# A change to a kernel

A Trainium2 kernel in raw Bass. Each change is traced through the code before it is run; then its result is given, and at the end why.

## The inputs

From the reference program:

~~~python
kernel_name = 'mk_adaln_d1_jaxref_r8_7783b9'
~~~

The reference program's inputs, by name, type and shape:

~~~text
L0_attn_x: float32 [4, 1024, 128]
L0_attn_Wqkv: float32 [128, 384]
L0_attn_Wproj: float32 [128, 128]
L0_attn_bproj: float32 [128]
L0_attn_alpha: float32 [16]
L0_attn_beta: float32 [16]
L0_attn_gamma: float32 [16]
L0_attn_A: float32 [4, 16, 16]
L0_attn_Wphi1: float32 [4, 16, 8]
L0_attn_bphi1: float32 [4, 8]
L0_attn_Wphi2: float32 [4, 8, 2]
L0_attn_bphi2: float32 [4, 2]
L0_attn_Wpsi1: float32 [4, 16, 16]
L0_attn_bpsi1: float32 [4, 16]
L0_attn_ln_g: float32 [4, 16]
L0_attn_ln_b: float32 [4, 16]
L0_attn_Wpsi2: float32 [4, 16, 2]
L0_attn_bpsi2: float32 [4, 2]
L0_attn_mixing: float32 [4]
L0_attn_temp_scale: float32 []
L0_ffn_W_in: float32 [128, 128]
L0_ffn_b_in: float32 [128]
L0_ffn_W_gate: float32 [128, 8]
L0_ffn_b_gate: float32 [8]
L0_ffn_W1: float32 [8, 128, 512]
L0_ffn_b1: float32 [8, 512]
L0_ffn_W2: float32 [8, 512, 128]
L0_ffn_b2: float32 [8, 128]
L0_ffn_W_out: float32 [128, 128]
L0_ffn_b_out: float32 [128]
L0_c: float32 [4, 128]
L0_wmod: float32 [128, 768]
~~~

## The kernel

This version passes the check below. Parts that the changes do not touch are left out, as marked.

~~~python
from contextlib import ExitStack
import concourse.bass as bass
from concourse import mybir
F32 = mybir.dt.float32
F32R = mybir.dt.float32r
ACT = mybir.ActivationFunctionType
ALU = mybir.AluOpType
X = mybir.AxisListType.X
P = 128
B, N, C = 4, 1024, 128
H, HD = 16, 8
T = 4
KI, KH, KO = 16, 8, 2
E, DM = 8, 512
NT = N // P
GH = 4
NG = H // GH
NI = B * NG
PARTS = 3 * HD
ROWS = PARTS + 2
HALF = 512
CH = DM // P
# ... lines 23 to 25 left out
UNITS = 16
# ... lines 27 to 34 left out
    back = [next(d for d in range(1, STEPS) if order[(s - d) % STEPS] == order[s]) for s in range(STEPS)]
    return order, back
# ... lines 37 to 43 stand in the diff
    def did(self, ins):
        ins.then_inc(self.sem, 1)
        self.n += 1
    def value(self):
        return self.n if self.base is None else self.base + self.n
    def wait(self):
        self.eng.wait_ge(self.sem, self.value())
    def link(self, ins):
        self.did(ins)
        self.wait()
    def enter(self, index, per):
        self.outer = (self.base, self.n)
        start = self.n if self.base is None else self.base + self.n
        self.base, self.n, self.per = index * per + start, 0, per
    def leave(self, times):
        assert self.n == self.per, (self.n, self.per)
        base, n = self.outer
        self.base, self.n = base, n + times * self.per
def build(nc, a, out):
    with ExitStack() as ctx:
        def sb(name, shape, dt=F32):
            return ctx.enter_context(nc.sbuf_tensor(name, shape, dt))
        sems = {}
        def sig(name):
            if name not in sems:
                sems[name] = ctx.enter_context(nc.semaphore(name))
            return sems[name]
        ps = ctx.enter_context(nc.psum_tensor("ps", [P, 8, HALF], F32))
        q_dram = nc.dram_tensor("q_dram", [B * H, ROWS, N], F32)
# ... lines 73 to 78 stand in the diff
        wmod = sb("wmod", [P, 6 * C]); cmod = sb("cmod", [B, C])
        b1rows = sb("b1rows", [E * CH, P]); b2 = sb("b2", [E, C])
        bproj_bc = sb("bproj_bc", [P, C]); bout_bc = sb("bout_bc", [P, C])
        bin_col = sb("bin_col", [P, 1]); bgate_bc = sb("bgate_bc", [P, E])
# ... lines 83 to 86 left out
        MB = B * H
        bphi2_bc = sb("bphi2_bc", [MB, HD]); bpsi1_bc = sb("bpsi1_bc", [MB, T * KI])
        lng_bc = sb("lng_bc", [MB, T * KI]); lnb_bc = sb("lnb_bc", [MB, T * KI])
# ... lines 90 to 102 stand in the diff
        xn = sb("xn", [P, NT, C]); hT = sb("hT", [P, N])
        hsum = sb("hsum", [P, 2 * B]); hmean = sb("hmean", [P, B])
        qk_hi = sb("qk_hi", [P, 2, N], F32R); qk_lo = sb("qk_lo", [P, 2, N], F32R)
        qkm = sb("qkm", [B, 2, C]); qk = sb("qk", [MB, KI]); qkT = sb("qkT", [KI, MB])
# ... lines 107 to 110 left out
        Q = [sb(f"Q{i}", [P, N], F32R) for i in range(2)]
        K = [sb(f"K{i}", [P, GH, N], F32R) for i in range(2)]
        V = [sb(f"V{i}", [P, NT, GH, 32]) for i in range(2)]
# ... lines 114 to 136 stand in the diff
            return (2, 3, 7)[B_BANK[s]]
        def a_bank(s, ffn):
            return s % 2 if ffn else (0, 1, 5)[A_BANK[s]]
        def tiles(i):
            return ps[:, i, :].rearrange("p (t c) -> p t c", c=P)
# ... lines 142 to 145 left out
        row = lambda v, n: v.partition_broadcast(n)
# ... lines 147 to 177 left out
        def _(sp):
            def load_group(it, p):
                for j in range(GH):
                    head = it * GH + j
# ... lines 182 to 189 stand in the diff
                    sp.dma_start(Q[p][PARTS + part:P:32, HALF * half:HALF * (half + 1)].rearrange(
                        "j (t n) -> j t n", n=P).bitcast(F32), mrows[16 * part:16 * part + 16, :]).then_inc(sig("max_rows"), 16)
            def store_heads(it, half):
                sp.wait_ge(sig("o_moved"), it * 2 + half + 2)
# ... lines 194 to 219 stand in the diff
            for dst, src in loads[:2]:
                sp.dma_start(dst, src).then_inc(sig("mod_loaded"), 16)
            for b in range(B):
                sp.dma_start(x_all[:, b * NT:(b + 1) * NT, :], a["L0_attn_x"][b].rearrange("(t p) c -> p t c", p=P)).then_inc(sig(f"x_loaded{b}"), 16)
# ... lines 224 to 232 stand in the diff
            load_expert(0, 0)
            with sp.Fori(0, B) as b:
                for r in range(2):
                    dram = (q_dram, k_dram)[r][:, :, :].rearrange("(b h) r n -> b h r n", h=H)[b]
                    sp.wait_ge(sig("lo_ready"), b * 4 + 3 + r + 1)
                    for part, src in enumerate(((qk_hi, qk_hi, qk_lo), (qk_hi, qk_lo, qk_hi))[r]):
                        sp.dma_start(dram[:, HD * part:HD * (part + 1), :], src[:, r, :].bitcast(F32)).then_inc(sig("qk_stored"), 16)
# ... lines 240 to 244 left out
            sp.wait_ge(sig("qk_stored"), B * 6 * 16 + 1)
            sp.wait_ge(sig("qk_zero"), 4)
            sp.wait_ge(sig("rows_stored"), 64)
            load_group(0, 0)
            sp.wait_ge(sig("fac_ready"), 1)
            sp.dma_start(fac_dram[:, :], fac[:, :]).then_inc(sig("fac_stored"), 16)
            sp.wait_ge(sig("fac_stored"), 16)
# ... lines 252 to 272 stand in the diff
            sp.wait_ge(sig("w_loaded0"), 32 * (NI + 1))
            sp.wait_ge(sig("qk_loaded"), 128 * (NI + 1))
            sp.wait_ge(sig("max_rows"), 32 * (2 * NI + 1))
        @block.tensor
        def _(pe):
            mm = nc.tensor.matmul
            def a_back(s, ffn):
                return 2 if ffn else A_BACK[s]
            def score_max(a_i, to, p):
                nt, mh, j = a_i // 8, a_i // 4 % 2, a_i % 4
                mm(bank(to), Q[p][:, P * nt:P * (nt + 1)], K[p][:, j, HALF * mh:HALF * (mh + 1)],
                   start=True, stop=True).then_inc(sig("max_scores"), 1)
# ... lines 285 to 305 stand in the diff
                    pe.wait_ge(sig("exps"), it * STEPS + 4 * (v + 1) + CREDIT["exps"])
                    if v == 0:
                        pe.wait_ge(sig("v_staged"), it + 1)
                    if mt == 0:
                        pe.wait_ge(sig("o_moved"), it * 2 + half + 1)
                    for j in range(GH):
                        m = mm(ps[32 * j:32 * j + 32, 4, :], V[p][:, mt, j, :], probs[:, 4 * (mt % 2) + j, :],
                               start=(mt == 0), stop=(mt == NT - 1), tile_position=(0, 32 * j))
                    m.then_inc(sig("pv_done"), 1)
                for s in range(STEPS):
                    if s == LAG:
                        pe.wait_ge(sig("qk_loaded"), it * 128 + 256)
                    pe.wait_ge(sig("maxed"), it * STEPS + AHEAD + s + 1 - a_back(s, ffn))
                    score_max((s - LAG) % STEPS, a_bank(s, ffn), p if s < LAG else 1 - p)
                    half, mt, j = s // 32, s % 32 // 4, s % 4
                    if s % 32 == 0:
                        pe.wait_ge(sig("max_rows"), it * 64 + 32 * half + 32)
                    pe.wait_ge(sig("exps"), it * STEPS + s + 1 - B_BACK[s] + CREDIT["exps"])
                    if s == TURN[0] + 4:
                        pe.wait_ge(sig("max_moved"), it * 2 + 2)
                    if s == TURN[1] + 4:
                        pe.wait_ge(sig("max_moved"), it * 2 + 3)
# ... lines 328 to 334 stand in the diff
                        expert_down(s // 4 - 1, fi)
                    if s in TURN:
                        last = max(i for i in range(s) if B_BANK[i] == 2)
                        pe.wait_ge(sig("exps"), it * STEPS + last + 1 + CREDIT["exps"])
                        move_max(it * 2 + 1 + TURN.index(s), None)
                if ffn:
                    expert_down(UNITS - 1, fi)
                pv(2 * NT - 1)
            def post(b):
                pe.wait_ge(sig("o_normed"), b + 1)
                for t in range(NT):
                    m = mm(ps[:, 4 + t // 4, P * (t % 4):P * (t % 4 + 1)], oc[:, P * t:P * (t + 1)], wproj_g[:, b, :], start=True, stop=True)
                    if t % 4 == 3:
                        m.then_inc(sig("proj_done"), 1)
                for t in range(NT):
                    pe.wait_ge(sig("h2_normed"), b * NT + t + 1)
# ... lines 351 to 353 left out
                for f in range(2):
                    pe.wait_ge(sig("h2_modded"), b * 2 + f + 1)
# ... lines 356 to 381 stand in the diff
                pe.wait_ge(sig("y_ready"), b * 2 + 2)
            pe.wait_ge(sig("ident"), 2)
            pe.wait_ge(sig("mod_loaded"), 32)
            nc.tensor.transpose(ps[:, 0, 0:B], cmod[:, :], ident[0:B, 0:B]).then_inc(sig("c_turned"), 1)
# ... lines 386 to 392 left out
            pe.wait_ge(sig("loaded"), 16 * len(loads[2:]))
            nc.tensor.transpose(ps[:, 4, 0:E * CH], b1rows[:, :], ident[0:E * CH, 0:E * CH]).then_inc(sig("b1_turned"), 1)
            pe.wait_ge(sig("b1_ready"), 1)
            with pe.Fori(0, B) as b:
                for t in range(NT):
                    pe.wait_ge(sig("x_normed"), b * NT + t + 1)
                    m = nc.tensor.transpose(ps[:, t // 4, P * (t % 4):P * (t % 4 + 1)], xn[:, t, :], ident[:, :])
                    if t % 4 == 3:
                        m.then_inc(sig("x_turned"), 1)
                pe.wait_ge(sig("lo_ready"), b * 4 + 1)
                pe.wait_ge(sig("v_kept"), b * 2 + 1)
                for f in range(2):
                    pe.wait_ge(sig("h_ready"), b * 2 + f + 1)
                    for r in range(2):
                        mm(bank(2 + 2 * r + f), wqkv[:, C * r:C * (r + 1)], hT[:, HALF * f:HALF * (f + 1)], start=True, stop=True).then_inc(sig("qk_done"), 1)
# ... lines 408 to 418 left out
            nc.tensor.transpose(ps[0:KI, 1, 0:MB], qk[:, :], ident[0:MB, 0:MB]).then_inc(sig("ka_pe"), 1)
            pe.wait_ge(sig("ka_sb"), 1)
            mm(ps[0:T * KI, 0, 0:MB], ka_a[:, :, :].rearrange("d t e -> d (t e)"), qkT[:, :], start=True, stop=True).then_inc(sig("ka_pe"), 1)
            pe.wait_ge(sig("lo_ready"), 4 * B + 1)
            mm(ps[0:T * KH, 2, 0:MB], ka_phi1[:, :, :].rearrange("d t e -> d (t e)"), qkT[:, :], start=True, stop=True).then_inc(sig("ka_pe"), 1)
            pe.wait_ge(sig("blocks_loaded"), 16 * len(blocks))
            pe.wait_ge(sig("ka_sb"), 2)
            mm(ps[0:MB, 3, 0:T * KI], axT[:, :], ka_psi1[:, :], start=True, stop=True).then_inc(sig("ka_pe"), 1)
            pe.wait_ge(sig("ka_phi"), 1)
            mm(ps[0:MB, 4, 0:HD], phiT[:, :], ka_phi2[:, :], start=True, stop=True).then_inc(sig("ka_pe"), 1)
            pe.wait_ge(sig("ka_gelu"), 1)
            nc.tensor.transpose(ps[0:T * KI, 5, 0:MB], psi[:, :, :].rearrange("m t g -> m (t g)"), ident[0:MB, 0:MB]).then_inc(sig("ka_pe"), 1)
            pe.wait_ge(sig("v_kept"), 2 * B + 1)
            pe.wait_ge(sig("ka_sb"), 3)
            mm(ps[0:MB, 6, 0:HD], psiT[:, :], ka_psi2[:, :], start=True, stop=True).then_inc(sig("ka_pe"), 1)
# ... lines 434 to 444 left out
            with pe.Fori(1, B) as b:
                with pe.Fori(0, NG // 2) as gp:
                    for p in range(2):
                        main(b * NG + gp * 2 + p, p, True, b * NG + gp * 2 + p - NG)
                finish(b - 1)
                post(b)
# ... lines 451 to 471 stand in the diff
                        act.wait_ge(sig("pv_done"), it * 16 + s // 4 + 1)
# ... lines 473 to 479 stand in the diff
                act.wait_ge(sig("h2_turned"), b * 2 + 2)
                for f in range(2):
# ... lines 482 to 501 stand in the diff
            act.wait_ge(sig("var1"), B * NT)
            act_fn(std[:, :], mv[:, :, 1], ACT.Sqrt, bias=eps_col[:, 0:1]).then_inc(sig("std1"), 1)
            act.wait_ge(sig("b1_ready"), 1)
            with act.Fori(0, B) as b:
                for f in range(2):
                    act.wait_ge(sig("x_turned"), b * 2 + f + 2)
                    act_fn(hT[:, HALF * f:HALF * (f + 1)], bank(f), ACT.Identity, scale=mod_col[:, 1, bass.ds(b, 1)], bias=mod_col[:, 0, bass.ds(b, 1)],
                           accum_out=hsum[:, bass.ds(b * 2 + f, 1)]).then_inc(sig("h_ready"), 1)
                act.wait_ge(sig("qk_stored"), b * 96 + 1)
                for f in range(2):
                    for r in range(2):
                        act.wait_ge(sig("qk_done"), b * 4 + 2 * f + r + 1)
                        act_fn(qk_hi[:, r, HALF * f:HALF * (f + 1)], bank(2 + 2 * r + f), ACT.Identity, scale=qk_scale[:, r:r + 1]).then_inc(sig("hi_ready"), 1)
                for f in range(2):
                    act.wait_ge(sig("v_done"), b * 2 + f + 1)
                    act_fn(v_all[:, bass.ds(b * NG, NG), 4 * f:4 * f + 4, :].rearrange("p g t c -> p t g c"), bank(6 + f).rearrange("p (t g c) -> p t g c", t=4, g=NG), ACT.Copy).then_inc(sig("v_kept"), 1)
            act.wait_ge(sig("means_done"), 1)
            for r in range(2):
                act_fn(qkm[:, r, :], ps[0:B, 0, C * r:C * (r + 1)], ACT.Copy).then_inc(sig("means_ready"), 1)
            act.wait_ge(sig("ka_pe"), 3)
            act_fn(phiT[:, :], ps[0:T * KH, 2, 0:MB], ACT.Silu, bias=ka_bphi1[:, 0:1]).then_inc(sig("ka_phi"), 1)
            act.wait_ge(sig("ka_var"), 1)
            act_fn(pst[:, :], psv[:, :], ACT.Sqrt, bias=eps_col[0:MB, 0:1], scale=1.0 / KI).then_inc(sig("ka_std"), 1)
            act.wait_ge(sig("ka_psi"), 1)
            act_fn(psi[:, :, :], psq[:, :, :], ACT.Gelu).then_inc(sig("ka_gelu"), 1)
            with act.Fori(0, NG // 2) as gp:
                for p in range(2):
                    main(gp * 2 + p, p, False, None)
            post(0)
            with act.Fori(1, B) as b:
# ... lines 532 to 544 stand in the diff
            tt, tsc, stt = nc.vector.tensor_tensor, nc.vector.tensor_scalar, nc.vector.scalar_tensor_tensor
            red = nc.vector.tensor_reduce
            def take_max(a_i, at, count):
                nt, mh, j = a_i // 8, a_i // 4 % 2, a_i % 4
                dve.wait_ge(sig("max_scores"), count + 1)
                red(mxp[:, nt, mh, j:j + 1], bank(at), X, ALU.max).then_inc(sig("maxed"), 1)
            def split_max(half, done, p, k, staged):
# ... lines 552 to 562 left out
                tt(mparts[:, 1, :], mrow[:, :], mparts[:, 0, :].bitcast(F32), ALU.subtract).then_inc(sig("max_parts"), 1)
            def move_max(count, stored):
                dve.wait_ge(sig("max_turned"), count + 1)
# ... lines 566 to 582 stand in the diff
                    dve.wait_ge(sig(f"o_stored{half}"), it * 64 + 1)
                    nc.vector.tensor_copy(oT[:, half, :], bank(4)).then_inc(sig("o_moved"), 1)
                for s in range(STEPS):
                    take_max((s - LAG) % STEPS, a_bank(s, ffn), it * STEPS + AHEAD + s)
                    if s == LAG - 1:
                        split_max(1, it * STEPS + AHEAD + s + 1, p, it * 2 + 1, it + 1)
                    if s == LAG + 31:
                        split_max(0, it * STEPS + AHEAD + s + 1, 1 - p, it * 2 + 2, it + 2)
                    if s == 22:
                        move_max(it * 2 + 1, it * 64 + 32)
                    if s == 54:
# ... lines 594 to 603 stand in the diff
                ch.link(nc.vector.reciprocal(den[:, :], den[:, :]))
                dve.wait_ge(sig("fac_loaded"), 16 * B)
                stt(oc[:, :], oc[:, :], vfac[:, bass.ds(b, 1)], den[:, :], ALU.mult, ALU.mult).then_inc(sig("o_normed"), 1)
                dve.wait_ge(sig("xg_ready"), b + 1)
                dve.wait_ge(sig("y_ready"), b * 2)
                for f in range(2):
                    dve.wait_ge(sig("proj_done"), b * 2 + f + 1)
                    ch.did(tt(x1[:, 4 * f:4 * f + 4, :], tiles(4 + f), xg[:, 4 * f:4 * f + 4, :], ALU.add))
                ch.wait()
# ... lines 613 to 619 stand in the diff
                dve.wait_ge(sig("std2"), b + 1)
                ch.link(nc.vector.reciprocal(sd2[:, :], sd2[:, :]))
# ... lines 622 to 627 stand in the diff
                tt(lg[:, :, :], lg[:, :, :], over_experts(gm), ALU.subtract).then_inc(sig("logits_shifted"), 1)
                dve.wait_ge(sig("logit_exps"), b + 1)
                ch.link(red(gm[:, :], pr[:, :, :], X, ALU.add))
                ch.link(nc.vector.reciprocal(gm[:, :], gm[:, :]))
                ch.link(tt(pr[:, :, :], pr[:, :, :], over_experts(gm), ALU.mult))
                for src, pick in ((pr, g1), (g0, g2)):
# ... lines 634 to 637 left out
                    ch.link(tt(pick[:, :, :], pick[:, :, :], over_experts(gm), ALU.is_equal))
                    if pick is g1:
                        ch.link(stt(g0[:, :, :], g1[:, :, :], -2.0, pr[:, :, :], ALU.mult, ALU.add))
                ch.link(tt(g1[:, :, :], g1[:, :, :], g2[:, :, :], ALU.add))
# ... lines 642 to 648 stand in the diff
                dve.wait_ge(sig("stored"), b * 16 + 1)
                dve.wait_ge(sig("x1b_ready"), b + 1)
                for f in range(2):
                    dve.wait_ge(sig("wout_done"), b * 2 + f + 2)
                    tt(y[:, 4 * f:4 * f + 4, :], tiles(5 + f), x1[:, 4 * f:4 * f + 4, :], ALU.add).then_inc(sig("y_ready"), 1)
            nc.vector.memset(eps_col[:, :], EPS).then_inc(sig("eps_set"), 1)
            for i in range(E):
# ... lines 656 to 662 stand in the diff
            for i in range(2):
# ... lines 664 to 687 left out
            dve.wait_ge(sig("loaded"), 16 * len(loads[2:]))
# ... lines 689 to 700 left out
            nc.vector.tensor_copy(b1T[:, :], ps[:, 4, 0:E * CH]).then_inc(sig("b1_ready"), 1)
            with dve.Fori(0, B) as b:
                dve.wait_ge(sig("x_turned"), b * 2 + 1)
                for t in range(NT):
                    i = b * NT + t
                    tsc(xn[:, t, :], x_all[:, i, :], mv[:, bass.ds(i, 1), 0], rstd[:, bass.ds(i, 1)], ALU.subtract, ALU.mult).then_inc(sig("x_normed"), 1)
# ... lines 707 to 728 left out
            red(psv[:, :], psq[:, :, :], X, ALU.add).then_inc(sig("ka_var"), 1)
# ... lines 730 to 733 left out
            tt(psq[:, :, :], psq[:, :, :], grp(lnb_bc), ALU.add).then_inc(sig("ka_psi"), 1)
# ... lines 735 to 743 left out
            tsc(fac[:, :], fac[:, :], 1.0, gamma_col[:, 0:1], ALU.add, ALU.mult).then_inc(sig("fac_ready"), 1)
# ... lines 745 to 756 left out
            with dve.Fori(1, B) as b:
                ch.enter(b - 1, NG * PER + POST)
                with dve.Fori(0, NG // 2) as gp:
                    inner = Chain(dve, ch.sem)
                    inner.base, inner.n = ch.base + gp * (2 * PER), 0
                    keep, ch = ch, inner
# ... lines 763 to 765 left out
                    ch = keep
                ch.n += NG * PER
                finish(b - 1)
                post(b)
# ... lines 770 to 803 stand in the diff
                for t in range(NT):
                    m = nc.gpsimd.tensor_tensor(x1[:, t, :], x1[:, t, :], bout_g[:, b, :], ALU.add)
                m.then_inc(sig("x1b_ready"), 1)
            nc.gpsimd.memset(ident[:, :], 0.0).then_inc(sig("ident"), 1)
            for w in (ka_phi2, ka_psi1, ka_psi2):
                nc.gpsimd.memset(w[:, :], 0.0).then_inc(sig("blocks_zero"), 1)
            pool.wait_ge(sig("ident"), 1)
            nc.gpsimd.affine_select(out=ident[:, :], in_=ident[:, :], compare_op=ALU.not_equal, fill=1.0,
                                    base=0, pattern=[[-1, P]], channel_multiplier=1).then_inc(sig("ident"), 1)
            pool.wait_ge(sig("v_ones"), 2)
            pool.wait_ge(sig("loaded"), 16 * len(loads[2:]))
            pool.wait_ge(sig("b1_ready"), 1)
# ... lines 816 to 821 stand in the diff
                    main(gp * 2 + p, p, False, 0, gp * 2 + p)
# ... lines 823 to 839 stand in the diff
    from concourse import mybir as _mybir
# ... lines 841 to 851 left out
~~~

## The check

Each version is built for the chip and then run in the instruction-level simulator with its race detector on. The run must end, and the outputs must be finite and agree with the reference within bounds. A version can fail by a data race, a semaphore race, a deadlock, NaN or inf, wrong values, a read of memory that it has not written, or a refusal by the build. The simulator fills memory that was never written with NaN and refuses most reads of bytes that still belong to an earlier tile.

## Change 1, to the kernel above

~~~diff
--- before.py
+++ after.py
@@ -37,7 +37,7 @@
 TURN = (20, 52)
 B_BANK, B_BACK = rotation([s + i for s in TURN for i in range(4)])
 A_BANK, A_BACK = rotation(())
-CREDIT = {"exps": 8, "w2_done": 2, "pv_done": 2, "o_moved": 1, "relus": 1, "moe_added": 1, "x_turned": 1, "lo_ready": 1, "v_kept": 1, "qk_stored": 1, "wout_done": 1, "stored": 1, "o_stored0": 1, "o_stored1": 1}
+CREDIT = {"exps": 8, "w2_done": 2, "pv_done": 2, "o_moved": 1, "relus": 1, "w_split1": 1, "moe_taken": 1, "moe_added": 2, "x_turned": 1, "lo_ready": 1, "v_kept": 1, "qk_stored": 1, "wout_done": 1, "stored": 1, "o_stored0": 1, "o_stored1": 1}
 class Chain:
     def __init__(self, eng, sem):
         self.eng, self.sem, self.n, self.base = eng, sem, 0, None
@@ -73,6 +73,7 @@
         k_dram = nc.dram_tensor("k_dram", [B * H, ROWS, N], F32)
         o_dram = nc.dram_tensor("o_dram", [B * H, 2 * HD, N], F32)
         mean_dram = nc.dram_tensor("mean_dram", [2, B, C], F32)
+        route_dram = nc.dram_tensor("route_dram", [E, N], F32)
         fac_dram = nc.dram_tensor("fac_dram", [B * H, HD], F32)
         wqkv = sb("wqkv", [P, 3 * C]); wproj = sb("wproj", [P, C])
         win = sb("win", [P, C]); wout = sb("wout", [P, C]); wgate = sb("wgate", [P, E])
@@ -90,13 +91,14 @@
         bpsi2_bc = sb("bpsi2_bc", [MB, HD]); mix_bc = sb("mix_bc", [MB, T])
         temp_bc = sb("temp_bc", [MB, 1]); gamma_col = sb("gamma_col", [MB, 1])
         ident = sb("ident", [P, P]); rev = sb("rev", [P, E])
-        siluT = sb("siluT", [P, B]); silu_bc = sb("silu_bc", [P, B, P])
+        siluT = sb("siluT", [P, B])
         mod_col = sb("mod_col", [P, 4, B])
         gate_bc = sb("gate_bc", [P, 2, B * C])
         wproj_g = sb("wproj_g", [P, B, C]); wout_g = sb("wout_g", [P, B, C])
         bproj_g = sb("bproj_g", [P, B, C]); bout_g = sb("bout_g", [P, B, C])
         b1T = sb("b1T", [P, E * CH])
-        eps_col = sb("eps_col", [P, 1]); qk_scale = sb("qk_scale", [P, 2]); credit = sb("credit", [P, 16])
+        eps_col = sb("eps_col", [P, 1]); qk_scale = sb("qk_scale", [P, 2]); credit = sb("credit", [P, len(CREDIT) + 1])
+        pool_wait = sb("pool_wait", [P, 1])
         x_all = sb("x_all", [P, B * NT, C]); v_all = sb("v_all", [P, NI, NT, GH * HD])
         stats = sb("stats", [P, B * NT, 6]); mv = sb("mv", [P, B * NT, 2])
         std = sb("std", [P, B * NT]); rstd = sb("rstd", [P, B * NT])
@@ -114,23 +116,28 @@
         beta_g = [sb(f"beta_g{i}", [P, GH]) for i in range(2)]
         probs = sb("probs", [P, 8, HALF])
         gt0, gt1 = probs[:, 0:2, :], probs[:, 2:4, :]
+        silu_bc = probs[:, 4, :].rearrange("p (b n) -> p b n", b=B)
         mxp = sb("mxp", [P, NT, 2, GH]); mx = sb("mx", [P, 16]); mxb = sb("mxb", [P, 16])
         mrow = sb("mrow", [P, 16]); mparts = sb("mparts", [P, 2, 16], F32R)
         mrows = sb("mrows", [32, P])
         oT = sb("oT", [P, 2, HALF])
-        w1 = [sb(f"w1_{i}", [P, DM]) for i in range(2)]
-        w2 = [sb(f"w2_{i}", [P, CH, C]) for i in range(2)]
+        w_raw = [sb(f"w_raw{i}", [P, DM + CH * C]) for i in range(2)]
+        w_hi, w_lo = qk_hi, qk_lo
         b1s = [sb(f"b1s{i}", [P, 2, CH]) for i in range(2)]
-        rts = [sb(f"rts{i}", [P, 2, NT]) for i in range(2)]
-        mid = sb("mid", [P, 2, HALF])
+        mid_hi = sb("mid_hi", [P, 2, HALF], F32R); mid_lo = sb("mid_lo", [P, 2, HALF], F32R)
+        x_space = x_all[:, :, :].rearrange("p t c -> p (t c)")
+        route_bc = [x_space[:, N * i:N * (i + 1)] for i in range(2)]
+        weighted = x_space[:, 2 * N:3 * N].rearrange("p (i n) -> p i n", i=2)
+        mid = x_space[:, 3 * N:4 * N].rearrange("p (i n) -> p i n", i=2)
         oc = sb("oc", [P, N]); den = sb("den", [P, N])
         xg = sb("xg", [P, NT, C]); x1 = sb("x1", [P, NT, C])
         st2 = sb("st2", [P, NT, 6]); mv2 = sb("mv2", [P, NT, 2]); sd2 = sb("sd2", [P, NT])
-        tT = sb("tT", [P, N])
+        t_raw = oc
+        t_hi = sb("t_hi", [P, N], F32R); t_lo = sb("t_lo", [P, N], F32R)
         lg = sb("lg", [P, NT, E]); pr = sb("pr", [P, NT, E]); g0 = sb("g0", [P, NT, E])
         g1 = sb("g1", [P, NT, E]); g2 = sb("g2", [P, NT, E]); gm = sb("gm", [P, NT])
         route = sb("route", [P, NT, E]); routeT = sb("routeT", [E, N])
-        acc = sb("acc", [P, NT, C]); accT = sb("accT", [P, N]); y = sb("y", [P, NT, C])
+        accT = sb("accT", [P, N]); y = sb("y", [P, NT, C])
         def bank(i):
             return ps[:, i, :]
         def b_bank(s):
@@ -182,8 +189,16 @@
                     sp.dma_start(Q[p][32 * j:32 * j + ROWS, :].bitcast(F32), q_dram[head]).then_inc(sig("qk_loaded"), 16)
                     sp.dma_start(K[p][32 * j:32 * j + ROWS, j, :].bitcast(F32), k_dram[head]).then_inc(sig("qk_loaded"), 16)
             def load_expert(e, u):
-                sp.dma_start(w1[u][:, :], a["L0_ffn_W1"][e]).then_inc(sig(f"w_loaded{u}"), 16)
-                sp.dma_start(w2[u][:, :, :], a["L0_ffn_W2"][e].rearrange("(c p) d -> p c d", p=P)).then_inc(sig(f"w_loaded{u}"), 16)
+                sp.dma_start(w_raw[u][:, 0:DM], a["L0_ffn_W1"][e]).then_inc(sig(f"w_loaded{u}"), 16)
+                sp.dma_start(w_raw[u][:, DM:].rearrange("p (c d) -> p c d", d=C), a["L0_ffn_W2"][e].rearrange("(c p) d -> p c d", p=P)).then_inc(sig(f"w_loaded{u}"), 16)
+            def load_routes(g, fi, batches):
+                sp.wait_ge(sig("route_stored"), batches * 16)
+                sp.wait_ge(sig("moe_taken"), fi * 4 + 1)
+                for u in range(2):
+                    sp.dma_start(route_bc[u], row(route_dram[g * 2 + u], P)).then_inc(sig("route_loaded"), 16)
+            def load_residual(b):
+                sp.wait_ge(sig("h2_normed"), b * NT)
+                sp.dma_start(xg[:, :, :], a["L0_attn_x"][b].rearrange("(t p) c -> p t c", p=P)).then_inc(sig("xg_loaded"), 16)
             def max_rows(count, p, half):
                 sp.wait_ge(sig("max_moved"), count + 1)
                 for part in range(2):
@@ -194,26 +209,29 @@
                 for j in range(GH):
                     sp.dma_start(o_dram[it * GH + j, :, HALF * half:HALF * (half + 1)],
                                  oT[32 * j:32 * j + 2 * HD, half, :]).then_inc(sig(f"o_stored{half}"), 16)
-            def main(it, p, ffn, g, fi):
+            def main(it, p, ffn, g, fi, b=None):
                 sp.wait_ge(sig("exps"), it * STEPS + CREDIT["exps"])
                 load_group((it + 1) % NI, 1 - p)
                 if ffn:
-                    sp.wait_ge(sig("w2_done"), fi * UNITS + 2)
+                    load_routes(g, fi, b)
+                    sp.wait_ge(sig("w_split1"), fi + 1)
                     load_expert(g * 2 + 1, 1)
                 max_rows(it * 2 + 1, p, 1)
                 store_heads(it, 0)
                 max_rows(it * 2 + 2, 1 - p, 0)
                 if ffn:
-                    sp.wait_ge(sig("w2_done"), fi * UNITS + UNITS // 2 + 2)
+                    sp.wait_ge(sig("w_split0"), fi + 1)
                     load_expert((g * 2 + 2) % E, 0)
                 store_heads(it, 1)
             def post(b):
-                sp.wait_ge(sig("proj_done"), b * 2)
+                sp.wait_ge(sig("logits"), b)
                 sp.wait_ge(sig("o_stored0"), (b + 1) * NG * GH * 16 + 1)
                 sp.wait_ge(sig("o_stored1"), (b + 1) * NG * GH * 16 + 1)
                 o_b = o_dram[:, :, :].rearrange("(b h) r n -> b h r n", h=H)[b]
                 sp.dma_start(oc[:, :], o_b[:, 0:HD, :]).then_inc(sig("o_loaded"), 16)
                 sp.dma_start(den[:, :], o_b[:, HD:2 * HD, :]).then_inc(sig("o_loaded"), 16)
+                sp.wait_ge(sig("route_rows"), b * 2 + 2)
+                sp.dma_start(route_dram[:, :], routeT[:, :]).then_inc(sig("route_stored"), 16)
             def finish(b, n):
                 sp.wait_ge(sig("y_ready"), 2 * n + 2)
                 sp.dma_start(out[b].rearrange("(t p) c -> p t c", p=P), y[:, :, :]).then_inc(sig("stored"), 16)
@@ -224,9 +242,9 @@
             for dst, src in loads[2:]:
                 sp.dma_start(dst, src).then_inc(sig("loaded"), 16)
             sp.wait_ge(sig("row_values"), 2)
-            for dram, src in ((q_dram, acc), (k_dram, y)):
+            for dram, src in ((q_dram, accT[0:B * H, :]), (k_dram, y[0:B * H, :, :].rearrange("p t c -> p (t c)"))):
                 for part in range(2):
-                    sp.dma_start(dram[:, PARTS + part, :], src[0:B * H, :, :].rearrange("p t c -> p (t c)")).then_inc(sig("rows_stored"), 16)
+                    sp.dma_start(dram[:, PARTS + part, :], src).then_inc(sig("rows_stored"), 16)
             sp.wait_ge(sig("blocks_zero"), 3)
             for dst, src in blocks:
                 sp.dma_start(dst, src).then_inc(sig("blocks_loaded"), 16)
@@ -252,21 +270,24 @@
             for b in range(B):
                 sp.dma_start(vfac[:, b:b + 1], fac_dram[b * H:(b + 1) * H, :].rearrange("h (d o) -> (h d) o", o=1)).then_inc(sig("fac_loaded"), 16)
             max_rows(0, 0, 0)
+            load_residual(0)
             with sp.Fori(0, NG // 2) as gp:
                 for p in range(2):
                     main(gp * 2 + p, p, False, None, None)
             post(0)
             with sp.Fori(1, B) as b:
+                load_residual(b)
                 with sp.Fori(0, NG // 2) as gp:
                     for p in range(2):
                         g = gp * 2 + p
-                        main(b * NG + g, p, True, g, b * NG + g - NG)
+                        main(b * NG + g, p, True, g, b * NG + g - NG, b)
                 finish(b - 1, b - 1)
                 post(b)
             with sp.Fori(0, NG) as g:
-                sp.wait_ge(sig("w2_done"), g * UNITS + (NI - NG) * UNITS + 2)
+                load_routes(g, g + (NI - NG), B)
+                sp.wait_ge(sig("w_split1"), g + (NI - NG) + 1)
                 load_expert(g * 2 + 1, 1)
-                sp.wait_ge(sig("w2_done"), g * UNITS + (NI - NG) * UNITS + UNITS // 2 + 2)
+                sp.wait_ge(sig("w_split0"), g + (NI - NG) + 1)
                 load_expert((g * 2 + 2) % E, 0)
             finish(B - 1, B - 1)
             sp.wait_ge(sig("stored"), B * 16 + 1)
@@ -285,21 +306,24 @@
             def move_max(count, n):
                 pe.wait_ge(sig("max_parts"), count + 1)
                 nc.tensor.transpose(ps[0:32, 7, 0:P], mparts[:, :, :].rearrange("p a b -> p (a b)").bitcast(F32), ident[:, :]).then_inc(sig("max_turned"), 1)
-            def expert_up(q, base, fi):
+            def in_parts(to, w, w_other, x, x_other, start, stop):
+                mm(to, w, x, start=start, stop=False)
+                mm(to, w_other, x, start=False, stop=False)
+                return mm(to, w, x_other, start=False, stop=stop)
+            def expert_up(q, to, fi, depth=1):
                 u, th, c = q // 8, q // 4 % 2, q % 4
                 if q % 8 == 0:
-                    pe.wait_ge(sig(f"w_loaded{u}"), fi * 32 + 32)
-                pe.wait_ge(sig("relus"), fi * UNITS + q + 1)
-                mm(bank(5), w1[u][:, P * c:P * (c + 1)], tT[:, HALF * th:HALF * (th + 1)], start=True, stop=True).then_inc(sig("w1_done"), 1)
+                    pe.wait_ge(sig(f"w_split{u}"), fi + 1 + u)
+                pe.wait_ge(sig("relus"), fi * UNITS + q + 2 - depth)
+                w, tok = slice(P * c, P * (c + 1)), slice(HALF * th, HALF * (th + 1))
+                in_parts(bank(to), w_hi[:, u, w], w_lo[:, u, w], t_hi[:, tok], t_lo[:, tok], True, True).then_inc(sig("w1_done"), 1)
             def expert_down(q, fi):
                 u, th, c = q // 8, q // 4 % 2, q % 4
-                pe.wait_ge(sig("relus"), fi * UNITS + q + 2)
+                pe.wait_ge(sig("mid_split"), fi * UNITS + q + 1)
                 if c == 0:
-                    pe.wait_ge(sig("moe_added"), fi * 4 + q // 4 + 1)
-                for tt in range(4):
-                    m = mm(ps[:, 6, P * tt:P * (tt + 1)], mid[:, q % 2, P * tt:P * (tt + 1)], w2[u][:, c, :],
-                           start=(c == 0 and tt == 0), stop=(c == CH - 1), skip_group_check=True)
-                m.then_inc(sig("w2_done"), 1)
+                    pe.wait_ge(sig("moe_taken"), fi * 4 + q // 4 + 1)
+                w = slice(DM + C * c, DM + C * (c + 1))
+                in_parts(bank(6), w_hi[:, u, w], w_lo[:, u, w], mid_hi[:, q % 2, :], mid_lo[:, q % 2, :], c == 0, c == CH - 1).then_inc(sig("w2_done"), 1)
             def main(it, p, ffn, fi):
                 def pv(v):
                     half, mt = v // NT, v % NT
@@ -328,7 +352,7 @@
                     mm(bank(b_bank(s)), K[p][:, j, P * mt:P * (mt + 1)], Q[p][:, HALF * half:HALF * (half + 1)],
                        start=True, stop=True).then_inc(sig("scores"), 1)
                     if ffn and s % 4 == 0:
-                        expert_up(s // 4, None, fi)
+                        expert_up(s // 4, 5, fi)
                     if s % 4 == 3 and s > 3:
                         pv(s // 4 - 1)
                     if ffn and s % 4 == 2 and s > 4:
@@ -356,26 +380,21 @@
                     mm(bank(f), win[:, :], hT[:, HALF * f:HALF * (f + 1)], start=True, stop=True).then_inc(sig("win_done"), 1)
                 pe.wait_ge(sig("t_ready"), b * 2 + 2)
                 for t in range(NT):
-                    m = mm(ps[:, 2, E * t:E * (t + 1)], tT[:, P * t:P * (t + 1)], wgate[:, :], start=True, stop=True)
+                    m = mm(ps[:, 2, E * t:E * (t + 1)], t_raw[:, P * t:P * (t + 1)], wgate[:, :], start=True, stop=True)
                 m.then_inc(sig("logits"), 1)
                 pe.wait_ge(sig("routed"), b + 1)
                 for t in range(NT):
                     m = nc.tensor.transpose(ps[0:E, 4 + t // 4, P * (t % 4):P * (t % 4 + 1)], route[:, t, :], ident[:, :])
                 m.then_inc(sig("route_turned"), 1)
                 pe.wait_ge(sig("route_rows"), b * 2 + 2)
-                for t in range(NT):
-                    m = mm(ps[:, 6 + t // 4, P * (t % 4):P * (t % 4 + 1)], routeT[:, P * t:P * (t + 1)], b2[:, :], start=True, stop=True)
+                for f in range(2):
+                    m = mm(bank(6 + f), b2[:, :], routeT[:, HALF * f:HALF * (f + 1)], start=True, stop=True)
                 m.then_inc(sig("b2_mixed"), 1)
                 pe.wait_ge(sig("moe_started"), b * 2 + 2)
+                pe.wait_ge(sig("t_split"), b * 2 + 2)
             def finish(b):
-                pe.wait_ge(sig("moe_added"), b * 16 + 17)
-                for t in range(NT):
-                    m = nc.tensor.transpose(ps[:, 2 + t // 4, P * (t % 4):P * (t % 4 + 1)], acc[:, t, :], ident[:, :])
-                    if t % 4 == 3:
-                        m.then_inc(sig("moe_turned"), 1)
-                for t in range(NT):
-                    if t % 4 == 0:
-                        pe.wait_ge(sig("moe_cols"), b * 2 + t // 4 + 1)
+                pe.wait_ge(sig("moe_added"), b * 16 + 16 + CREDIT["moe_added"])
+                for t in range(NT):
                     m = mm(ps[:, 5 + t // 4, P * (t % 4):P * (t % 4 + 1)], accT[:, P * t:P * (t + 1)], wout_g[:, b, :], start=True, stop=True)
                     if t % 4 == 3:
                         m.then_inc(sig("wout_done"), 1)
@@ -451,21 +470,24 @@
             with pe.Fori(0, NG) as g:
                 fi = g + (NI - NG)
                 for q in range(UNITS):
-                    expert_up(q, None, fi)
-                    if q:
-                        expert_down(q - 1, fi)
-                expert_down(UNITS - 1, fi)
+                    expert_up(q, (0, 1, 5, 7)[q % 4], fi, 4 if q >= 3 else 1)
+                    if q >= 2:
+                        expert_down(q - 2, fi)
+                for q in range(UNITS - 2, UNITS):
+                    expert_down(q, fi)
             finish(B - 1)
         @block.scalar
         def _(act):
             act_fn = nc.scalar.activation
-            def relu(q, pf, fi):
+            def relu(q, at, pf, fi):
                 u, c = q // 8, q % 4
                 if q == 0:
                     act.wait_ge(sig("ffn_staged"), fi + 1)
                 act.wait_ge(sig("w1_done"), fi * UNITS + q + 1)
                 act.wait_ge(sig("w2_done"), fi * UNITS + q + 1)
-                act_fn(mid[:, q % 2, :], bank(5), ACT.Relu, bias=b1s[pf][:, u, c:c + 1]).then_inc(sig("relus"), 1)
+                for dst in (mid_hi, mid):
+                    m = act_fn(dst[:, q % 2, :], bank(at), ACT.Relu, bias=b1s[pf][:, u, c:c + 1])
+                m.then_inc(sig("relus"), 1)
             def main(it, p, ffn, fi):
                 for s in range(STEPS):
                     if s % 4 == 0:
@@ -473,7 +495,7 @@
                     act.wait_ge(sig("scores"), it * STEPS + s + 1)
                     act_fn(probs[:, s % 8, :], bank(b_bank(s)), ACT.Exp).then_inc(sig("exps"), 1)
                     if ffn and s % 4 == 0:
-                        relu(s // 4, p, fi)
+                        relu(s // 4, 5, p, fi)
             def post(b):
                 act.wait_ge(sig("var2"), b * NT + NT)
                 act_fn(sd2[:, :], mv2[:, :, 1], ACT.Sqrt, bias=eps_col[:, 0:1]).then_inc(sig("std2"), 1)
@@ -482,20 +504,18 @@
                     act_fn(hT[:, HALF * f:HALF * (f + 1)], bank(6 + f), ACT.Identity, scale=mod_col[:, 3, bass.ds(b, 1)], bias=mod_col[:, 2, bass.ds(b, 1)]).then_inc(sig("h2_modded"), 1)
                 for f in range(2):
                     act.wait_ge(sig("win_done"), b * 2 + f + 1)
-                    act_fn(tT[:, HALF * f:HALF * (f + 1)], bank(f), ACT.Identity, bias=bin_col[:, 0:1]).then_inc(sig("t_ready"), 1)
+                    act_fn(t_raw[:, HALF * f:HALF * (f + 1)], bank(f), ACT.Identity, bias=bin_col[:, 0:1]).then_inc(sig("t_ready"), 1)
+                for f in range(2):
+                    act_fn(t_hi[:, HALF * f:HALF * (f + 1)], bank(f), ACT.Identity, bias=bin_col[:, 0:1]).then_inc(sig("t_hi_ready"), 1)
                 act.wait_ge(sig("logits_shifted"), b + 1)
                 act_fn(pr[:, :, :], lg[:, :, :], ACT.Exp).then_inc(sig("logit_exps"), 1)
                 act.wait_ge(sig("route_turned"), b + 1)
+                act.wait_ge(sig("route_stored"), b * 16)
                 for f in range(2):
                     act_fn(routeT[:, HALF * f:HALF * (f + 1)], ps[0:E, 4 + f, :], ACT.Copy).then_inc(sig("route_rows"), 1)
                 act.wait_ge(sig("b2_mixed"), b + 1)
                 for f in range(2):
-                    act_fn(acc[:, 4 * f:4 * f + 4, :], tiles(6 + f), ACT.Copy).then_inc(sig("moe_started"), 1)
-            def finish(b):
-                act.wait_ge(sig("wout_done"), b * 2 + 1)
-                for f in range(2):
-                    act.wait_ge(sig("moe_turned"), b * 2 + f + 1)
-                    act_fn(accT[:, HALF * f:HALF * (f + 1)], bank(2 + f), ACT.Copy).then_inc(sig("moe_cols"), 1)
+                    act_fn(accT[:, HALF * f:HALF * (f + 1)], bank(6 + f), ACT.Copy).then_inc(sig("moe_started"), 1)
             act.wait_ge(sig("c_turned"), 1)
             act_fn(siluT[:, :], ps[:, 0, 0:B], ACT.Silu).then_inc(sig("silu_ready"), 1)
             act.wait_ge(sig("eps_set"), 1)
@@ -532,13 +552,11 @@
                 with act.Fori(0, NG // 2) as gp:
                     for p in range(2):
                         main(b * NG + gp * 2 + p, p, True, b * NG + gp * 2 + p - NG)
-                finish(b - 1)
                 post(b)
             with act.Fori(0, NG // 2) as gp:
                 for p in range(2):
                     for q in range(UNITS):
-                        relu(q, p, gp * 2 + p + (NI - NG))
-            finish(B - 1)
+                        relu(q, (0, 1, 5, 7)[q % 4], p, gp * 2 + p + (NI - NG))
         @block.vector
         def _(dve):
             ch = Chain(dve, sig("dve_steps"))
@@ -566,17 +584,12 @@
                 if stored is not None:
                     dve.wait_ge(sig("max_rows"), stored)
                 nc.vector.tensor_copy(mrows[:, :], ps[0:32, 7, 0:P]).then_inc(sig("max_moved"), 1)
-            def moe_add(k, pf, fi, batches):
+            def weigh(k, fi):
                 u, th = k // 2, k % 2
-                if k == 0:
-                    dve.wait_ge(sig("moe_started"), batches * 2)
                 dve.wait_ge(sig("w2_done"), fi * UNITS + 4 * k + 6)
-                dve.wait_ge(sig("ffn_staged"), fi + 1)
+                dve.wait_ge(sig("route_loaded"), fi * 32 + 32)
                 dve.wait_ge(sig("moe_added"), fi * 4 + k + 1)
-                for i in range(4):
-                    t = 4 * th + i
-                    m = stt(acc[:, t, :], ps[:, 6, P * i:P * (i + 1)], rts[pf][:, u, t:t + 1], acc[:, t, :], ALU.mult, ALU.add)
-                m.then_inc(sig("moe_added"), 1)
+                tt(weighted[:, k % 2, :], bank(6), route_bc[u][:, HALF * th:HALF * (th + 1)], ALU.mult).then_inc(sig("moe_taken"), 1)
             def main(it, p, ffn, fi, b):
                 def o_move(half):
                     dve.wait_ge(sig("pv_done"), it * 16 + 8 * half + 10)
@@ -594,10 +607,10 @@
                         move_max(it * 2 + 2, it * 64 + 64)
                     if s == 37:
                         o_move(0)
-                    if ffn and s % 16 == 5 and s > 16:
-                        moe_add(s // 16 - 1, p, fi, b)
+                    if ffn and s % 16 == 3 and s > 16:
+                        weigh(s // 16 - 1, fi)
                 if ffn:
-                    moe_add(3, p, fi, b)
+                    weigh(3, fi)
                 o_move(1)
             def post(b):
                 dve.wait_ge(sig("o_loaded"), b * 32 + 32)
@@ -613,7 +626,7 @@
                 for t in range(NT):
                     ch.did(nc.vector.bn_stats(st2[:, t, :], x1[:, t, :]))
                 ch.wait()
-                nc.vector.memset(credit[:, 15:16], 0.0)
+                nc.vector.memset(credit[:, len(CREDIT):], 0.0)
                 for t in range(NT):
                     nc.vector.bn_aggr(mv2[:, t, :], st2[:, t, :]).then_inc(sig("var2"), 1)
                 dve.wait_ge(sig("var2"), b * NT + NT)
@@ -622,6 +635,9 @@
                 dve.wait_ge(sig("h2_turned"), b * 2)
                 for t in range(NT):
                     tsc(xn[:, t, :], x1[:, t, :], mv2[:, t, 0:1], sd2[:, t:t + 1], ALU.subtract, ALU.mult).then_inc(sig("h2_normed"), 1)
+                for f in range(2):
+                    dve.wait_ge(sig("t_hi_ready"), b * 2 + f + 1)
+                    tt(t_lo[:, HALF * f:HALF * (f + 1)], t_raw[:, HALF * f:HALF * (f + 1)], t_hi[:, HALF * f:HALF * (f + 1)].bitcast(F32), ALU.subtract).then_inc(sig("t_split"), 1)
                 dve.wait_ge(sig("logits"), b + 1)
                 ch.link(tt(lg[:, :, :], ps[:, 2, 0:NT * E].rearrange("p (t e) -> p t e", e=E), over_tiles(bgate_bc), ALU.add))
                 ch.link(red(gm[:, :], lg[:, :, :], X, ALU.max))
@@ -642,7 +658,7 @@
                 ch.link(tt(pr[:, :, :], pr[:, :, :], g1[:, :, :], ALU.mult))
                 ch.link(red(gm[:, :], pr[:, :, :], X, ALU.add))
                 ch.link(nc.vector.reciprocal(gm[:, :], gm[:, :]))
-                dve.wait_ge(sig("ffn_staged"), b * NG)
+                dve.wait_ge(sig("route_turned"), b)
                 tt(route[:, :, :], pr[:, :, :], over_experts(gm), ALU.mult).then_inc(sig("routed"), 1)
             POST = 1 + 2 + NT + 1 + 2 + 3 + 11 + 4
             def finish(b):
@@ -656,7 +672,7 @@
                 nc.vector.memset(rev[:, i:i + 1], float(E - i)).then_inc(sig("rev_set"), 1)
             dve.wait_ge(sig("rev_set"), E)
             ch.did(nc.vector.memset(qk_scale[:, 1:2], 1.0))
-            nc.vector.memset(acc[:, :, :], 0.0).then_inc(sig("row_values"), 1)
+            nc.vector.memset(accT[:, :], 0.0).then_inc(sig("row_values"), 1)
             nc.vector.memset(y[:, :, :], 1.0).then_inc(sig("row_values"), 1)
             for i, (name, n) in enumerate(CREDIT.items()):
                 nc.vector.memset(credit[:, i:i + 1], 0.0).then_inc(sig(name), n)
@@ -770,34 +786,70 @@
                 ch.leave(B - 1)
             with dve.Fori(0, NG // 2) as gp:
                 for p in range(2):
-                    for k in range(4):
-                        moe_add(k, p, gp * 2 + p + (NI - NG), B)
+                    fi = gp * 2 + p + (NI - NG)
+                    for q in range(UNITS):
+                        dve.wait_ge(sig("relus"), fi * UNITS + q + 2)
+                        tt(mid_lo[:, q % 2, :], mid[:, q % 2, :], mid_hi[:, q % 2, :].bitcast(F32), ALU.subtract).then_inc(sig("mid_split"), 1)
+                        if q % 4 == 1 and q > 1:
+                            weigh(q // 4 - 1, fi)
+                    weigh(3, fi)
             finish(B - 1)
         @block.gpsimd
         def _(pool):
+            ch = Chain(pool, sig("pool_steps"))
             def stage(group, p):
                 for j in range(GH):
                     m = nc.gpsimd.tensor_copy(V[p][:, :, j, 0:HD], v_all[:, group, :, HD * j:HD * (j + 1)])
                 m.then_inc(sig("v_staged"), 1)
                 nc.gpsimd.tensor_copy(beta_g[p][:, :], beta_bc[:, bass.ds(group * GH, GH)]).then_inc(sig("beta_staged"), 1)
-            def stage_ffn(p, g):
-                nc.gpsimd.tensor_copy(b1s[p][:, :, :].rearrange("p u c -> p (u c)"), b1T[:, bass.ds(g * 2 * CH, 2 * CH)])
-                for u in range(2):
-                    m = nc.gpsimd.tensor_copy(rts[p][:, u, :], route[:, :, g * 2 + u])
-                m.then_inc(sig("ffn_staged"), 1)
+            def stage_biases(p, g):
+                nc.gpsimd.tensor_copy(b1s[p][:, :, :].rearrange("p u c -> p (u c)"), b1T[:, bass.ds(g * 2 * CH, 2 * CH)]).then_inc(sig("ffn_staged"), 1)
+            PIECES = 4
+            sub = nc.gpsimd.tensor_tensor
+            def split_weights(u, piece, loaded, free):
+                if piece == 0:
+                    pool.wait_ge(sig(f"w_loaded{u}"), loaded)
+                    if free is not None:
+                        pool.wait_ge(sig("w2_done"), free)
+                        sub(pool_wait[:, :], ident[:, 0:1], ident[:, 0:1], ALU.mult)
+                size = (DM + CH * C) // PIECES
+                part = slice(piece * size, (piece + 1) * size)
+                ch.link(nc.gpsimd.tensor_copy(w_hi[:, u, part], w_raw[u][:, part]))
+                m = sub(w_lo[:, u, part], w_raw[u][:, part], w_hi[:, u, part].bitcast(F32), ALU.subtract)
+                if piece == PIECES - 1:
+                    m.then_inc(sig(f"w_split{u}"), 1)
+            def add_weighted(k, fi, batches):
+                pool.wait_ge(sig("moe_taken"), fi * 4 + k + 2)
+                if k == 0:
+                    pool.wait_ge(sig("moe_started"), batches * 2)
+                th = slice(HALF * (k % 2), HALF * (k % 2 + 1))
+                pool.wait_ge(sig("moe_added"), fi * 4 + k + CREDIT["moe_added"])
+                sub(accT[:, th], accT[:, th], weighted[:, k % 2, :], ALU.add).then_inc(sig("moe_added"), 1)
+            def ffn_steps(fi, batches, split):
+                for q in range(UNITS):
+                    if split:
+                        pool.wait_ge(sig("relus"), fi * UNITS + q + 2)
+                        sub(mid_lo[:, q % 2, :], mid[:, q % 2, :], mid_hi[:, q % 2, :].bitcast(F32), ALU.subtract).then_inc(sig("mid_split"), 1)
+                    if q < PIECES:
+                        split_weights(1, q, fi * 32 + 32, fi * UNITS + 2)
+                    if 10 <= q < 10 + PIECES:
+                        split_weights(0, q - 10, fi * 32 + 64, fi * UNITS + 10)
+                    if q % 4 == 1 and q > 1:
+                        add_weighted(q // 4 - 1, fi, batches)
+                add_weighted(3, fi, batches)
             def main(it, p, ffn, b, g):
                 if ffn:
                     pool.wait_ge(sig("exps"), it * STEPS - STEPS + CREDIT["exps"])
-                    pool.wait_ge(sig("o_moved"), it * 2 - 1)
-                    pool.wait_ge(sig("routed"), b)
-                    stage_ffn(p, g)
+                    stage_biases(p, g)
                 pool.wait_ge(sig("pv_done"), it * 16 + 2)
                 pool.wait_ge(sig("maxed"), it * STEPS + AHEAD)
                 stage((it + 1) % NI, 1 - p)
+                if ffn:
+                    ffn_steps(it - NG, b, True)
             def residual(b):
-                pool.wait_ge(sig("h2_normed"), b * NT)
-                for t in range(NT):
-                    m = nc.gpsimd.tensor_tensor(xg[:, t, :], x_all[:, b * NT + t, :], bproj_g[:, b, :], ALU.add)
+                pool.wait_ge(sig("xg_loaded"), b * 16 + 16)
+                for t in range(NT):
+                    m = nc.gpsimd.tensor_tensor(xg[:, t, :], xg[:, t, :], bproj_g[:, b, :], ALU.add)
                 m.then_inc(sig("xg_ready"), 1)
             def residual2(b):
                 pool.wait_ge(sig("h2_normed"), b * NT + NT)
@@ -816,6 +868,9 @@
             pool.wait_ge(sig("v_kept"), 2 + 1)
             stage(0, 0)
             pool.wait_ge(sig("v_kept"), 2 * B + 1)
+            pool.wait_ge(sig("qk_stored"), B * 6 * 16 + 1)
+            for piece in range(PIECES):
+                split_weights(0, piece, 32, None)
             residual(0)
             with pool.Fori(0, NG // 2) as gp:
                 for p in range(2):
@@ -823,17 +878,26 @@
             residual2(0)
             with pool.Fori(1, B) as b:
                 residual(b)
+                ch.enter(b - 1, NG * 2 * PIECES)
                 with pool.Fori(0, NG // 2) as gp:
+                    inner = Chain(pool, ch.sem)
+                    inner.base = ch.base + gp * (4 * PIECES)
+                    keep, ch = ch, inner
                     for p in range(2):
                         main(b * NG + gp * 2 + p, p, True, b, gp * 2 + p)
+                    assert inner.n == 4 * PIECES
+                    ch = keep
+                ch.n += NG * 2 * PIECES
+                ch.leave(B - 1)
                 residual2(b)
-            pool.wait_ge(sig("routed"), B)
             with pool.Fori(0, NG // 2) as gp:
+                ch.enter(gp, 4 * PIECES)
                 for p in range(2):
                     fi = gp * 2 + p + (NI - NG)
                     pool.wait_ge(sig("relus"), fi * UNITS - UNITS + 1)
-                    pool.wait_ge(sig("moe_added"), fi * 4 - 3)
-                    stage_ffn(p, gp * 2 + p)
+                    stage_biases(p, gp * 2 + p)
+                    ffn_steps(fi, B, False)
+                ch.leave(NG // 2)
 def kernel(**inputs):
     import numpy as _np
     import concourse.bacc as _bacc
~~~

### Trace

1. The diff, in order.
 - `CREDIT`: adds `w_split1` 1 and `moe_taken` 1; `moe_added` becomes 2.
 - Buffers: `route_dram` is new. `silu_bc` moves into `probs[:, 4, :]`. `w_raw`, `mid_hi/lo`, `t_hi/lo` are new. `w_hi/w_lo` alias `qk_hi/qk_lo`, `t_raw` aliases `oc`, and `route_bc`, `weighted`, `mid` lie in `x_all`. `acc`, `rts`, `tT` go.
 - SP: `load_expert` fills `w_raw`; `load_routes` and `load_residual` are new; expert loads wait on `w_split0/1` instead of `w2_done`; `post` stores routes; row constants come from `accT` and `y`.
 - PE: `in_parts` (three matmuls), `expert_up` into bank 5 (0, 1, 5, 7 in the tail), `expert_down` waits on `mid_split`; `post` swaps the operands of its `b2` matmuls, and `finish` loses its transposes of `acc`.
 - ACT: `relu` writes `mid_hi` and `mid`; `t_hi`; `accT` from banks 6 and 7; its `finish` goes.
 - DVE: `weigh` replaces `moe_add`; `t_lo` split; tail `mid_lo` split.
 - Pool: `split_weights`, `add_weighted`, `ffn_steps`, its own `Chain`.

2. `silu_bc` in `probs[:, 4, :]`: HALF = 512 = 4 × 128, so the view has the old shape `[P, B, P]`. It belongs to the prologue, and `probs` is overwritten by exps in the main loop. The left-out prologue lines hold its writers and readers; nothing printed shows a conflict.

3. `w_hi, w_lo = qk_hi, qk_lo`. Does the first split overwrite rows still being stored? Pool does `pool.wait_ge(sig("qk_stored"), B * 6 * 16 + 1)`: 385 with the credit of 1, the full count of all 24 stores. SP issued those after `lo_ready`, so the ACT writes and the DVE split precede them. Size: `[P, 2, 1024]`, and `w_raw` has DM + CH·C = 512 + 512 = 1024 columns. It fits, and this closes.

4. `x_all` reuse. `load_routes(0, 0, 1)` waits for `route_stored` ≥ 16, after `post(0)`. The residual now comes from `xg_loaded`, so `x_all` is no longer read by `residual`. The route DMA writes `route_bc` after that, and the prologue's normalisation of `x_all` is ahead of it through the attention chain. Closed.

5. `t_raw = oc`. The DMA into `oc` waits for `logits` ≥ b, and ACT writes `t_raw` after `win_done`, which follows the projection matmuls on PE's in-order queue. DVE forms `t_lo` after `t_hi_ready`, and PE ends `post` on `t_split` ≥ 2b + 2. Closed.

6. Weight counts. Initial `load_expert(0, 0)` gives `w_loaded0` = 32; the initial pool split waits 32 and makes `w_split0` = 1. In ffn trip fi = 0 (it = 4, b = 1), PE's first `expert_up` needs `w_split0` ≥ 1: met. SP's `load_expert(1, 1)` waits `w_split1` ≥ 1: met by the credit. Pool's `split_weights(1, ...)` waits `w_loaded1` ≥ 32 and `w2_done` ≥ 2 at q = 0 (credit 2): both can be met. Second half, PE q = 8, needs `w_split1` ≥ 0 + 1 + 1 = 2: pool ends it at q = 3. Closed.

7. Second load of slot 0. Where does pool wait for it, and when does SP issue it? Pool in `ffn_steps`: `if 10 <= q < 10 + PIECES: split_weights(0, q - 10, fi * 32 + 64, ...)`. At fi = 0, q = 10, piece 0 waits `w_loaded0` ≥ 64. Only 32 exist, since non-ffn trips load no expert. The other 32 come from SP's `load_expert((g * 2 + 2) % E, 0)` in this same trip. The final `w_loaded0` wait of 32·(NI+1) agrees: one initial load plus one per fi, so none is extra.

8. What stands in front of that load on SP? In order: `max_rows(it * 2 + 1, p, 1)`, `store_heads(it, 0)`, `max_rows(it * 2 + 2, 1 - p, 0)`, then the wait on `w_split0` ≥ 1, then the load. The third begins with `sp.wait_ge(sig("max_moved"), count + 1)`: for it = 4, count = 10, so `max_moved` ≥ 11. `max_moved` has no entry in `CREDIT`. Move 0 makes 1, move it·2+1 = 9 makes 10, and move 10 makes 11.

9. Who makes move 10? DVE runs `move_max(it * 2 + 2, ...)` at s = 54, waiting for `max_turned` ≥ 11. That increment is on PE's transpose, issued by `move_max(it * 2 + 1 + TURN.index(s), None)` with TURN = (20, 52): index 1, at PE step s = 52. PE's own wait for `max_moved` it·2+3 at s = 56 agrees with the count.

10. Does PE reach s = 52 while pool stands at q = 10? PE calls `expert_down(s // 4 - 1, fi)` when s % 4 == 2 and s > 4. At s = 46 that is q = 10, waiting `mid_split` ≥ 11. At s = 50 it is q = 11, waiting `mid_split` ≥ 12. `mid_split` has no credit, and in `main` only pool increments it, once per q, just before its weight pieces. Pool at q = 10 has made 11, then stands in `split_weights(0, 0, 64, 10)`. The twelfth comes at pool q = 11, after the load.

11. Can another instruction break the circle? DVE does not increment `mid_split` outside its tail. PE's `move_max` at s = 52 is later in PE's program than the s = 50 wait. SP has no other place that loads slot 0 in this trip. So PE (s = 50) waits for pool, pool for SP's load, SP for DVE's move 10, and DVE for PE's s = 52 transpose. The circle does not depend on timing.

12. Is the trip reached? The first four attention trips have no ffn. `post(0)` waits: `route_rows` ≥ 2 on SP, `t_split` ≥ 2 on PE, and ACT's `route_stored` ≥ 0. All are met by forward steps. In the first ffn trip the units q = 0 to 10 run: `add_weighted(0)` at q = 5 needs `moe_taken` ≥ 2, from DVE `weigh(0)` at s = 19, or at s = 35 by its condition s % 16 == 3 and s > 16 (s = 19 gives k = 0). It needs `w2_done` ≥ 6, from `expert_down(3)` at PE s = 18. Pool q = 9 adds k = 1 after `expert_down(7)` at s = 34. Both are reached.

13. Remaining places, briefly. In the tail SP has no `max_rows` before the second load, so the circle is absent there. PE banks 0, 1, 5, 7 with depth 4 wait `relus` four units back, which matches bank reuse. `in_parts` keeps one accumulation group in a bank, with start on the first matmul, as the Trainium skill's PSUM page asks.

14. Weighing: the memory aliases tried are closed by semaphores. The cycle of steps 7 to 11 is certain on every schedule in the first ffn trip, before any output is stored. The forecast is a deadlock.

Verdict before the run: it deadlocks (chance of passing: 4 in 100).

### Result

The version deadlocked.

~~~text
DeadlockException: Deadlock detected!
simulate(): machine quiescent with 13 timeline(s) still parked — deadlock:
  Core 0: PE waits for DVE, DVE waits for PE.
  The program has branches, so an instruction said to be still to come may never run.
  Core 0: PE is stuck at I-2852 (Matmult, kernel.py:310): mid_split (Sem178) is 11 and must be >= 12. DVE I-8136 (TensorTensor, kernel.py:792) would add 1, but comes 319 instructions after I-7491, where DVE is stuck; 63 more instructions would add to it.
  Core 0: DVE is stuck at I-7491 (TensorReduce, kernel.py:568): max_scores (Sem158) is 355 and must be >= 356. PE I-2246 (Matmult, kernel.py:304) adds 1 on each pass of its loop, and PE is stuck in that loop at I-2852; 127 more instructions would add to it.
  Core 0: ACT is stuck at I-5161 (Activation, kernel.py:496): scores (Sem162) is 307 and must be >= 308. PE I-2253 (Matmult, kernel.py:352) adds 1 on each pass of its loop, and PE is stuck in that loop at I-2852; 127 more in
~~~

## Trying a fix

Steps 7 to 11 found this circle. PE's `mid_split` at 11, needing 12, is step 10's wait at s = 50; DVE's `max_scores` 355 and ACT's `scores` 307 starve behind PE. The cut message omits Pool and SP. Slot 0's load must precede the second `max_rows`.

~~~diff
--- before.py
+++ after.py
@@ -217,10 +217,9 @@
                     sp.wait_ge(sig("w_split1"), fi + 1)
                     load_expert(g * 2 + 1, 1)
+                    sp.wait_ge(sig("w_split0"), fi + 1)
+                    load_expert((g * 2 + 2) % E, 0)
                 max_rows(it * 2 + 1, p, 1)
                 store_heads(it, 0)
                 max_rows(it * 2 + 2, 1 - p, 0)
-                if ffn:
-                    sp.wait_ge(sig("w_split0"), fi + 1)
-                    load_expert((g * 2 + 2) % E, 0)
                 store_heads(it, 1)
             def post(b):
~~~

`w_split0` reaches fi + 1 in the trip before, or in the prologue for fi = 0, so SP now loads slot 0 without needing PE step 52. The same wait still protects `w_raw[0]`, and the `w_loaded0` counts do not change. Pool can then make the twelfth `mid_split`. The printed tail already loads in this order. The remaining risk is a race or wrong values that the deadlock hid, perhaps in the new aliases beside left-out lines; a pass is likelier than not. Chance of passing: 80 in 100.

The patched version passed the check.

The pass confirms that the first feed-forward trip no longer deadlocks; the patched version was not run on a chip. The patch cures the fault, gives up no part of the change, and adds no wait on a later step of the trip.

"Slot 0's load must precede the second `max_rows`" is too strong. From the code, starting Pool's slot 0 pieces at q = 12, after the thirteenth `mid_split`, would also open the circle; no run tested that.

## Why change 1 failed

The rule comes from the code: a wait whose increment lies behind itself never ends.

The kernel before the change had the same SP order, but there nothing in a trip consumed that trip's slot 0 load, so `max_rows` could stand before it. A chip would hang too (not run): the circle needs no particular timing.

The trace in hindsight. The forecast of a deadlock was right, and steps 7 to 11 decided it.

Step 11 needs a correction in "DVE for PE's s = 52 transpose": DVE parks earlier, in `take_max` of step 51, awaiting PE's `score_max` of step 51. The circle is the same.

Step 12 needs one in "or at s = 35": `weigh(0)` comes only at s = 19; s = 35 is k = 1.

Steps 2 and 3 rested partly on left-out prologue lines. The patched version passed with the aliases of steps 2 to 5 unchanged.

To carry over. When an engine waits for a load, list every wait ahead of that load on its issuing queue and check that none depends, directly or through other engines, on an increment that the waiting engine makes only after its own wait. Repeat the check when a change moves the consumer's wait earlier, as here from the next trip into the same trip.
